# A change to a kernel

A Trainium2 kernel in raw Bass. Each change is traced through the code before it is run; then its result is given, and at the end why.

## The inputs

From the reference program:

~~~python
kernel_name = 'mk_xattn_seq_d1_seqx_r2_f32fa6'
~~~

The reference program's inputs, by name, type and shape:

~~~text
x: float32 [2, 2048, 640]
ctx_768: float32 [2, 128, 384]
L0_xattn_Wq: float32 [640, 640]
L0_xattn_Wk: float32 [384, 640]
L0_xattn_Wv: float32 [384, 640]
L0_xattn_Wq_ca: float32 [4, 640]
L0_xattn_Wk_ca: float32 [384, 640]
L0_xattn_Wv_ca: float32 [384, 640]
L0_xattn_Wout: float32 [640, 640]
L0_xattn_b_out: float32 [640]
~~~

## The kernel

This version passes the check below. Parts that the changes do not touch are left out, as marked.

~~~python
import numpy as np
import concourse.bass as bass
from concourse import mybir
from contextlib import ExitStack
F32, F32R = mybir.dt.float32, mybir.dt.float32r
ALU, ACT, AX = mybir.AluOpType, mybir.ActivationFunctionType, mybir.AxisListType
P = 128
B, S, H = 2, 2048, 640
NH, D = 8, 80
CAD = 384
NT = 4
NK = P - NT
SCALE = float(D) ** -0.5
TILES = S // P
KT = H // P
CT = CAD // P
SETS, R = 2, 4
SW = R * NK
# ... lines 19 to 27 stand in the diff
    return [(i, c) for i in range(TILES)
            for c in range(index[i * P] // P, index[i * P + P - 1] // P + 1)]
def build(nc, x, ctx_in, wq, wk, wv, wqca, wkca, wvca, wout, bout, out):
    pairs = gather_pairs()
    ctx = ExitStack()
    with ctx:
        def sb(name, shape, dt=F32):
            return ctx.enter_context(nc.sbuf_tensor(name, shape, dt))
        def sem(name):
            return ctx.enter_context(nc.semaphore(name))
        ident = sb("ident", [P, P])
        one = sb("one", [P, 1])
        headmask = sb("headmask", [P, KT, NH])
        wca = sb("wca", [P, KT, NH, NT])
        sel = sb("sel", [P, len(pairs), P])
        kv = sb("kv", [D + 1, NH, 2, P])
        wh = sb("wh", [D + 1, NH, H])
        mm_hi = sb("mm_hi", [P, KT * SETS * BANK], F32R)
        mm_lo = sb("mm_lo", [P, KT * SETS * BANK], F32R)
        wk2 = sb("wk2", [P, KT, NH, NT])
        xin = sb("xin", [P, 2, H])
        xb = sb("xb", [P, 4, R, D + 1])
        negmax = sb("negmax", [P, 2, NH])
        top = sb("top", [P, 2, NH])
        sums = sb("sums", [P, 2, NH])
        rinv = sb("rinv", [P, TILES, NH])
        gs = sb("gs", [P, 2, NH, SLOTS])
# ... lines 55 to 61 stand in the diff
        s2 = sb("s2", [P, CT * NH, NT])
        e2 = sb("e2", [P, CT * NH, NT])
        m2 = sb("m2", [P, CT * NH])
        l2 = sb("l2", [P, CT * NH])
        r2 = sb("r2", [P, CT * NH])
        p2 = sb("p2", [P, CT, NH * NT])
        p2x = sb("p2x", [P, TILES, NH, NT])
        with nc.sbuf_tensor("ex", [P, TILES, NH, NK], F32) as ex:
            pass
        with (nc.sbuf_tensor("wq_in", [P, KT, H], F32) as wq_in, nc.sbuf_tensor("wkv_in", [P, 4, CT, H], F32) as wkv_in,
              nc.sbuf_tensor("ctx_tok", [P, B, CAD], F32) as ctx_tok, nc.sbuf_tensor("ctxT", [P, CT, B, P], F32) as ctxT,
              nc.sbuf_tensor("ones_row", [1, P], F32) as ones_row, nc.sbuf_tensor("wqca_in", [NT, H], F32) as wqca_in):
            pass
        reserve_ex = sb("reserve_ex", [P, TILES * NH * NK])
        with nc.sbuf_tensor("hs1", [P, CT, NH, D], F32) as hs1:
            pass
        with nc.sbuf_tensor("e", [P, R, CAD], F32) as e:
            pass
        with nc.sbuf_tensor("kv_next", [D, NH, 2, P], F32) as kv_next:
            pass
        xT_hi = sb("xT_hi", [P, 2, KT, P], F32R)
        xT_lo = sb("xT_lo", [P, 2, KT, P], F32R)
        with nc.sbuf_tensor("gT", [P, SETS, S], F32R) as gT:
            with nc.sbuf_tensor("aTm", [P, R, CAD], F32R) as aTm:
                pass
            with nc.sbuf_tensor("ns0", [D + 1, R, CAD], F32) as ns0:
                pass
        with nc.sbuf_tensor("ns1", [D + 1, R, CAD], F32) as ns1:
            pass
        with nc.sbuf_tensor("hs1T", [P, CT, KT, P], F32) as hs1T:
            pass
        probs = sb("probs", [P, 2, NH, P])
        pT_hi = sb("pT_hi", [P, 2, NH, P], F32R)
        pT_lo = sb("pT_lo", [P, 2, NH, P], F32R)
        res = sb("res", [P, 2, H])
        PS = ctx.enter_context(nc.psum_tensor("PS", [P, 8, BANK], F32))
        def flat(first, banks=2):
            return PS[:, first:first + banks, :].rearrange("p b n -> p (b n)")
        def scores_of(u):
# ... lines 101 to 106 stand in the diff
            return half[:, R * CAD:R * CAD + 4 * R * (D + 1)].rearrange("p (k n) -> p k n", k=4)
        def mm(half):
            return half[:, :].rearrange("p (k s n) -> p k s n", k=KT, s=SETS)
        def vw(half):
# ... lines 111 to 116 stand in the diff
        ident0, ident_made = sem("ident0"), sem("ident_made")
        wca_ps, wca_made = sem("wca_ps"), sem("wca_made")
        ctx_in_s, wkv_in_s, wq_in_s, wout_in_s = sem("ctx_loaded"), [sem("wk_loaded"), sem("wv_loaded")], sem("wq_loaded"), sem("wout_loaded")
        caT_made = sem("caT_made")
        ctxT_ps, ctxT_made, as_hi, as_made = sem("ctxT_ps"), sem("ctxT_made"), sem("as_hi"), sem("as_made")
# ... lines 122 to 126 left out
        sc_ps, top_made, negmax_made, exp_made = sem("sc_ps"), sem("top_made"), sem("negmax_made"), sem("exp_made")
        gs_hi, gs_made, gT_ps, gT_made = sem("gs_hi"), sem("gs_made"), sem("gT_ps"), sem("gT_made")
        rinv_made = sem("rinv_made")
        vw_ps, vwh_made, vwl_made = sem("vw_ps"), sem("vwh_made"), sem("vwl_made")
        aT_ps, aT_made = sem("aT_ps"), sem("aT_made")
        mx_ps, mx_made, asm_hi, asm_made = sem("mx_ps"), sem("mx_made"), sem("asm_hi"), sem("asm_made")
        xb_in = [sem(f"xb_in{k}") for k in range(4)]
        xh_made, xl_made, ehi_made, elo_made, elo3_made = (sem("xh_made"), sem("xl_made"), sem("ehi_made"), sem("elo_made"),
                                                           sem("elo3_made"))
        kept, reload_in, aTm_zero, aTm_ps, aTm_made = (sem("kept"), sem("reload_in"), sem("aTm_zero"), sem("aTm_ps"),
                                                       sem("aTm_made"))
        mpart_made = sem("mpart_made")
        nsa_made, nsd_made = sem("nsa_made"), sem("nsd_made")
        gk_made, sT_ps, e_made, pv_done, eh3_made = sem("gk_made"), sem("sT_ps"), sem("e_made"), sem("pv_done"), sem("eh3_made")
# ... lines 141 to 150 left out
        def _(sp):
# ... lines 152 to 157 left out
            sp.dma_start(kv[D:D + 1, 0, 1, :], ones_row[:, :]).then_inc(stored[1], 16)
            sp.wait_ge(wqT_made, NH)
            sp.dma_start(wqT_kept, wh[0:D, :, :]).then_inc(kept, 16)
# ... lines 161 to 163 left out
            for b in range(B):
                def load_x(i, u):
                    sp.dma_start(xin[:, u, :], x_rows[bass.ds(i * P + b * S, P), :]).then_inc(x_in[u], 16)
# ... lines 167 to 170 left out
                with sp.Fori(1, TILES // 2) as ni:
                    i = ni * 2
# ... lines 173 to 175 left out
                sp.wait_ge(mm_ps, (b + 1) * KT * SETS)
                sp.wait_ge(kept, 32)
                sp.dma_start(wh[0:D, :, :], wout.rearrange("(h d) n -> d h n", d=D)).then_inc(wout_in_s, 16)
                sp.dma_start(wh[D:D + 1, 0, :], bout.rearrange("(a n) -> a n", a=1)).then_inc(wout_in_s, 16)
                for s in range(SETS):
                    def load_xb(kt, k):
                        sp.dma_start(xb[:, k, :, 0:D], x_rows[bass.ds(kt * P + b * S, P), s * R * D:(s + 1) * R * D]
# ... lines 183 to 195 left out
                if b + 1 < B:
                    sp.wait_ge(vw_ps, (b + 1) * 2 * NH)
                    sp.dma_start(wh[0:D, :, :], wqT_kept).then_inc(reload_in, 16)
                    sp.dma_start(kv[0:D], kv_kept).then_inc(reload_in, 16)
                def store(i, u):
                    sp.wait_ge(res_made, i + (b * TILES + 2))
                    sp.dma_start(out_rows[bass.ds(i * P + b * S, P), :], res[:, u, :]).then_inc(stored[u], 16)
# ... lines 203 to 213 left out
        def _(pool):
# ... lines 215 to 220 left out
            nc.gpsimd.affine_select(out=headmask[:, :, :], in_=headmask[:, :, :], compare_op=ALU.is_ge, fill=0.0, base=0,
                                    pattern=[[P, KT], [-D, NH]], channel_multiplier=1).then_inc(ident0, 1)
            pool.wait_ge(ident0, 4)
            nc.gpsimd.affine_select(out=headmask[:, :, :], in_=headmask[:, :, :], compare_op=ALU.is_gt, fill=0.0, base=D,
                                    pattern=[[-P, KT], [D, NH]], channel_multiplier=-1).then_inc(mask_made, 1)
# ... lines 226 to 230 left out
            for n, (i, c) in enumerate(pairs):
                base = (CAD - 1) * P * i - (S - 1) * P * c
                nc.gpsimd.affine_select(out=sel[:, n, :], in_=sel[:, n, :], compare_op=ALU.is_ge, fill=0.0, base=base,
                                        pattern=[[CAD - 1, P]], channel_multiplier=-(S - 1)).then_inc(sel_made, 1)
            pool.wait_ge(sel_made, 1 + len(pairs))
            for n, (i, c) in enumerate(pairs):
                base = (CAD - 1) * P * i - (S - 1) * P * c
                nc.gpsimd.affine_select(out=sel[:, n, :], in_=sel[:, n, :], compare_op=ALU.is_gt, fill=0.0,
                                        base=(S - 1) - base, pattern=[[-(CAD - 1), P]],
                                        channel_multiplier=S - 1).then_inc(sel_made, 1)
            with pool.Fori(0, B) as b:
# ... lines 242 to 244 left out
                def x_low(kt, k):
                    pool.wait_ge(xh_made, b * 2 * TILES + kt + 1)
                    nc.gpsimd.tensor_tensor(xb_half(mm_lo)[:, k, :], xb[:, k].rearrange("p r d -> p (r d)"),
                                            xb_half(mm_hi)[:, k, :].bitcast(F32), ALU.subtract).then_inc(xl_made, 1)
                def low3(kt):
                    pool.wait_ge(eh3_made, b * 2 * TILES + kt + 1)
                    nc.gpsimd.tensor_tensor(e_half(mm_lo)[:, R - 1, :], e[:, R - 1, :], e_half(mm_hi)[:, R - 1, :].bitcast(F32),
                                            ALU.subtract).then_inc(elo3_made, 1)
                pool.wait_ge(gT_made, (b + 1) * TILES)
# ... lines 254 to 256 left out
                for s in range(SETS):
                    at = s * TILES
                    def step(kt, k, first=False, last=False):
                        if not (first and s == 0 and k < 2):
                            pool.wait_ge(sT_ps, b * 128 + at * 4 + kt * 4 + (4 * k - 4))
                        if last and k >= 2:
                            if s + 1 < SETS:
                                key_stack(s + 1, k - 2, k - 2)
                        else:
                            key_stack(s, kt + (k + 2), (k + 2) % 4)
                        if not (last and k == 3 and s + 1 == SETS):
                            x_low(kt + (at + k + 1), (k + 1) % 4)
                        low3(kt + (at + k))
                    for k in range(4):
                        step(0, k, first=True)
                    with pool.Fori(1, TILES // 4 - 1) as nkt:
                        kt = nkt * 4
                        for k in range(4):
                            step(kt, k)
                    for k in range(4):
                        step(TILES - 4, k, last=True)
                pool.wait_ge(rinv_made, (b + 1) * TILES)
                pool.wait_ge(s2_ps, b + 1)
                def normalise(i, u, first=False):
# ... lines 281 to 283 left out
                    if first:
# ... lines 285 to 289 left out
                with pool.Fori(1, TILES // 2) as ni:
                    i = ni * 2
# ... lines 292 to 295 left out
        def _(act):
            for h in range(NH):
                act.wait_ge(wqT_ps, h + 1)
                nc.scalar.activation(wh[0:D, h, :], flat(2 * (h % 2))[0:D, 0:H], ACT.Copy).then_inc(wqT_made, 1)
            with act.Fori(0, B) as b:
                for n in range(KT * SETS):
                    act.wait_ge(mm_ps, b * KT * SETS + n + 1)
                    nc.scalar.activation(mm(mm_hi)[:, n // 2, n % 2, 0:SW].rearrange("p (r k) -> p r k", r=R),
                                         PS[:, n % 4, :].rearrange("p (r k) -> p r k", r=R)[:, :, 0:NK],
                                         ACT.Copy).then_inc(mmh_made, 1)
                act.wait_ge(aTm_ps, b + 1)
                act.wait_ge(aTm_zero, b + 1)
                for r in range(R):
                    nc.scalar.activation(aTm[r * SLOTS:r * SLOTS + 16, r, :], PS[r * SLOTS:r * SLOTS + 16, 2, 0:CAD],
                                         ACT.Copy).then_inc(aTm_made, 1)
                def xT(i, u, ring=True):
                    act.wait_ge(xT_ps, b * TILES + i + 1)
                    if ring:
                        act.wait_ge(sc_ps, b * TILES + i + (-1))
                    nc.scalar.activation(xT_hi[:, u].rearrange("p k n -> p (k n)"), flat(0)[:, 0:H],
                                         ACT.Copy).then_inc(xTh_made, 1)
                def soft(i, u):
                    act.wait_ge(negmax_made, b * TILES + i + 1)
                    for h in range(NH):
                        last = nc.scalar.activation(
                            ex[:, bass.ds(i, 1), h, :].rearrange("p a k -> p (a k)"),
                            scores_of(u)[:, h // R, (h % R) * NK:(h % R + 1) * NK], ACT.Exp,
                            bias=negmax[:, u, h:h + 1], scale=SCALE, accum_out=sums[:, u, h:h + 1])
                    last.then_inc(exp_made, 1)
                def g(i):
                    act.wait_ge(gT_ps, b * TILES + i + 1)
                    nc.scalar.activation(gT[:, :, bass.ds(i * P, P)], PS[:, 1, P:P + SETS * P].rearrange("p (s n) -> p s n", s=SETS),
                                         ACT.Copy).then_inc(gT_made, 1)
                xT(0, 0, False)
                xT(1, 1, False)
                xT(2, 0)
                soft(0, 0)
                g(0)
                xT(3, 1)
                soft(1, 1)
                g(1)
                with act.Fori(1, TILES // 2 - 1) as ni:
                    i = ni * 2
                    for u in range(2):
                        xT(i + (u + 2), u)
                        soft(i + u, u)
                        g(i + u)
                soft(TILES - 2, 0)
# ... lines 344 to 349 stand in the diff
                def x_high(kt, k):
# ... lines 351 to 380 stand in the diff
                                         ACT.Copy).then_inc(hT_made, 1)
                vw_high(0, 1, 2, 3)
                hT(0)
                vw_high(4, 5)
# ... lines 385 to 394 stand in the diff
                        act.wait_ge(out_ps, b * TILES + i + (-1))
                    nc.scalar.activation(pT_hi[:, u].rearrange("p h n -> p (h n)"), flat(2 * u), ACT.Copy).then_inc(pTh_made, 1)
                pT(0, 0, False)
                pT(1, 1, False)
                with act.Fori(1, TILES // 2) as ni:
                    i = ni * 2
# ... lines 401 to 403 left out
        def _(dve):
# ... lines 405 to 408 left out
            nc.vector.memset(mpart[:, :, :], 0.0).then_inc(mx_made, 1)
            nc.vector.memset(mraw[:, :, :], 0.0).then_inc(mx_made, 1)
# ... lines 411 to 414 left out
            for j in range(KT):
                last = nc.vector.tensor_tensor(wca[:, j], PS[:, 0, j * NT:(j + 1) * NT].unsqueeze(1).broadcast_to([P, NH, NT]),
# ... lines 417 to 419 left out
            nc.vector.tensor_copy(ctxT[:, :, :, :].rearrange("p c b n -> p (c b n)"), flat(4)[:, 0:B * CAD]).then_inc(ctxT_made, 1)
            dve.wait_ge(ctxT_made, 1)
            nc.vector.tensor_copy(caT[:, :, :, :], ctxT[:, :, :, NK:P].rearrange("p c b t -> p b c t")).then_inc(caT_made, 1)
            for h in range(NH):
                dve.wait_ge(kv_ps, h + 1)
                for b, to in enumerate((kv, kv_next)):
                    nc.vector.tensor_copy(to[0:D, h], PS[0:D, 4 + h % 4, :].rearrange("p (a b n) -> p a b n", a=2, b=B)[:, :, b, :])\
                        .then_inc(kv_made, 1)
            with dve.Fori(0, B) as b:
                nc.vector.memset(aTm[:, :, :].bitcast(F32), 0.0).then_inc(aTm_zero, 1)
# ... lines 430 to 436 left out
                for c in range(CT):
                    nc.vector.tensor_copy(as_half(c, 0).bitcast(F32R), ca(c)).then_inc(as_hi, 1)
                dve.wait_ge(as_hi, (b + 1) * CT)
                for c in range(CT):
                    nc.vector.tensor_tensor(as_half(c, 1).bitcast(F32R), ca(c), as_half(c, 0), ALU.subtract).then_inc(as_made, 1)
                dve.wait_ge(wca_made, 1)
                for n in range(KT * SETS):
                    j, s = n // 2, n % 2
                    ps = PS[:, n % 4, :].rearrange("p (r k) -> p r k", r=R)
                    dve.wait_ge(mmh_made, b * KT * SETS + n + 1)
                    nc.vector.tensor_tensor(mm(mm_lo)[:, j, s, 0:SW].rearrange("p (r k) -> p r k", r=R), ps[:, :, 0:NK],
                                            mm(mm_hi)[:, j, s, 0:SW].bitcast(F32).rearrange("p (r k) -> p r k", r=R), ALU.subtract)
                    nc.vector.tensor_copy(wk2[:, j, s * R:(s + 1) * R, :], ps[:, :, NK:P]).then_inc(mml_made, 1)
                for s in range(SETS):
                    nc.vector.tensor_copy(mm(mm_hi)[:, :, s, SW:BANK], wca[:, :, s * R:(s + 1) * R, :].rearrange("p k r t -> p k (r t)"))\
                        .then_inc(mml_made, 1)
                dve.wait_ge(mml_made, b * 14 + 12)
                for s in range(SETS):
                    nc.vector.tensor_tensor(mm(mm_lo)[:, :, s, SW:BANK], wca[:, :, s * R:(s + 1) * R, :].rearrange("p k r t -> p k (r t)"),
                                            mm(mm_hi)[:, :, s, SW:BANK].bitcast(F32), ALU.subtract).then_inc(mml_made, 1)
                def xT(i, u):
                    dve.wait_ge(xTh_made, b * TILES + i + 1)
                    nc.vector.tensor_tensor(xT_lo[:, u].rearrange("p k n -> p (k n)"), flat(0)[:, 0:H],
                                            xT_hi[:, u].bitcast(F32).rearrange("p k n -> p (k n)"), ALU.subtract).then_inc(xTl_made, 1)
# ... lines 461 to 464 left out
                def soft(i, u, first=False):
                    dve.wait_ge(sc_ps, b * TILES + i + 1)
                    if not first:
                        dve.wait_ge(exp_made, b * TILES + i + (-1))
                    nc.vector.tensor_reduce(top[:, u, :].rearrange("p (s r) -> p s r", s=SETS), scores_of(u)[:, :, 0:SW].rearrange("p s (r k) -> p s r k", r=R),
                                            AX.X, ALU.max).then_inc(top_made, 1)
                    if not first:
                        dve.wait_ge(gT_ps, b * TILES + i + (-1))
                    for s in range(SETS):
                        nc.vector.tensor_copy(gs_half(u, s, 0).bitcast(F32R), g_rep(u, s)).then_inc(gs_hi, 1)
                    dve.wait_ge(gs_hi, b * 2 * TILES + i * 2 + 2)
                    for s in range(SETS):
                        last = nc.vector.tensor_tensor(gs_half(u, s, 1).bitcast(F32R), g_rep(u, s), gs_half(u, s, 0), ALU.subtract)
                    last.then_inc(gs_made, 1)
                    dve.wait_ge(top_made, b * TILES + i + 1)
                    dve.wait_ge(gs_made, b * TILES + i + 1)
                    nc.vector.tensor_scalar(negmax[:, u, :], top[:, u, :], -SCALE, None, ALU.mult).then_inc(negmax_made, 1)
# ... lines 482 to 492 stand in the diff
                xT(2, 0)
                soft(0, 0, True)
                inv(0, 0)
# ... lines 496 to 525 stand in the diff
                nc.vector.tensor_scalar(as_[:, :, :, 16].bitcast(F32R), mraw[:, :, :], -1.0, None, ALU.mult).then_inc(asm_hi, 1)
# ... lines 527 to 548 stand in the diff
                    dve.wait_ge(nT_ps, b * CT + c + 1)
                    nc.vector.reciprocal(rl[:, c, :].rearrange("p (s r) -> p s r", s=SETS), ps[:, :, :, D]).then_inc(rl_made, 1)
                    dve.wait_ge(rl_made, b * CT + c + 1)
                    for s in range(SETS):
                        last = nc.vector.tensor_tensor(hs1[:, c, s * R:(s + 1) * R, :], ps[:, s, :, 0:D],
                                                       rl[:, c, s * R:(s + 1) * R].unsqueeze(2).broadcast_to([P, R, D]), ALU.mult)
                    last.then_inc(hs1_made, 1)
                vw_low(0, 1)
                value_rows(0)
                value_rows(1)
                vw_low(2, 3)
                value_rows(2)
                vw_low(4, 5, 6, 7, 8, 9)
                dve.wait_ge(s2_ps, b + 1)
                sc2 = PS[:, 0, 0:CT * NH * NT].rearrange("p (g t) -> p g t", t=NT)
# ... lines 564 to 570 stand in the diff
                nc.vector.reciprocal(r2[:, :], l2[:, :]).then_inc(r2_made, 1)
# ... lines 572 to 581 stand in the diff
                                            pT_hi[:, u].bitcast(F32).rearrange("p h n -> p (h n)"), ALU.subtract).then_inc(pTl_made, 1)
                def add_x(i, u):
                    dve.wait_ge(out_ps, b * TILES + i + 1)
                    dve.wait_ge(x_in[u], b * TILES * 16 + (TILES // 2 + 1) * 16 + (i - u) * 8)
                    dve.wait_ge(stored[u], 16 + b * (TILES // 2) * 16 + (i - u) * 8)
                    nc.vector.tensor_tensor(res[:, u, :].rearrange("p (f n) -> p f n", f=2), PS[:, 4 + 2 * u:6 + 2 * u, 0:HALF],
                                            xin[:, u, :].rearrange("p (f n) -> p f n", f=2), ALU.add).then_inc(res_made, 1)
                pT(0, 0)
                with dve.Fori(0, TILES // 2 - 1) as ni:
                    i = ni * 2
# ... lines 592 to 598 left out
        def _(pe):
            mul = nc.tensor.matmul
            pe.wait_ge(stored[0], 16)
            pe.wait_ge(ident_made, 1)
            for j in range(KT):
                last = nc.tensor.transpose(PS[:, 0, j * NT:(j + 1) * NT], wqca_in[:, j * P:(j + 1) * P], ident[0:NT, 0:NT])
# ... lines 605 to 607 left out
            for h in range(NH):
                if h >= 2:
                    pe.wait_ge(wqT_made, h - 1)
                for j in range(KT):
                    last = nc.tensor.transpose(flat(2 * (h % 2))[0:D, j * P:(j + 1) * P], wq_in[:, j, h * D:(h + 1) * D], ident[:, :])
                last.then_inc(wqT_ps, 1)
            pe.wait_ge(ctx_in_s, 16)
            for c in range(CT):
# ... lines 616 to 620 left out
            for h in range(NH):
                if h >= 4:
                    pe.wait_ge(kv_made, 2 * (h - 3))
                for a in range(2):
                    pe.wait_ge(wkv_in_s[a], 32)
                    ps = PS[0:D, 4 + h % 4, a * B * P:(a + 1) * B * P].rearrange("p (b n) -> p b n", b=B)
                    for w, t0, t1 in ((2 * a, 0, NK), (2 * a + 1, NK, P)):
                        for c in range(CT):
                            last = mul(ps[:, :, t0:t1], wkv_in[:, w, c, h * D:(h + 1) * D], ctxT[:, c, :, t0:t1],
                                       start=(c == 0), stop=(c == CT - 1))
# ... lines 631 to 634 left out
            with pe.Fori(0, B) as b:
                pe.wait_ge(reload_in, 16 + b * 32)
                for n in range(KT * SETS):
                    if n >= 4:
                        pe.wait_ge(mml_made, b * 14 + n - 3)
                    for r in range(R):
                        h = (n % 2) * R + r
                        last = mul(PS[:, n % 4, r * P:(r + 1) * P], wh[0:D, h, (n // 2) * P:(n // 2 + 1) * P], kv[0:D, h, 0, :],
# ... lines 643 to 645 left out
                pe.wait_ge(as_made, (b + 1) * CT)
                for c in range(CT):
                    last = nc.tensor.transpose(PS[:, 2, c * P:(c + 1) * P], as_[:, c, 0:R, :].rearrange("p r n -> p (r n)"), ident[:, :])
                last.then_inc(aTm_ps, 1)
                def xT(i, u, first=False):
                    pe.wait_ge(x_in[u], b * TILES * 16 + (i - u) * 8 + 16)
                    if not first:
                        pe.wait_ge(gT_made, b * TILES + i + (-2))
# ... lines 654 to 674 stand in the diff
                                last = mul(scores_of(u)[:, s, :], l[:, u, j, :], mm(rr)[:, j, s, :],
                                           start=(j == 0 and n == 0), stop=(j == KT - 1 and n == 2))
                                done += 1
                                if g and done == 20:
# ... lines 679 to 689 stand in the diff
                    pe.wait_ge(gs_made, b * TILES + i + 1)
                    for s in range(SETS):
                        last = nc.tensor.transpose(PS[:, 1, P + s * P:P + (s + 1) * P],
                                                   gs[:, u, s * R:(s + 1) * R, :].rearrange("p r n -> p (r n)"), ident[:, :])
                    last.then_inc(gT_ps, 1)
                xT(0, 0, True)
                pe.wait_ge(xTl_made, b * TILES + 1)
                xT(1, 1, True)
                step(0, 0, False, True, False)
# ... lines 699 to 733 stand in the diff
                        pe.wait_ge(gk_made, b * 2 * TILES + s * TILES + kt + 1)
                    mul(PS[:, 4 + r, 0:CAD], gk[r * SLOTS:r * SLOTS + 18, k, :], aT[r * SLOTS:r * SLOTS + 18, s, :],
                        start=True, stop=True).then_inc(sT_ps, 1)
                def pv(s, kt, k, r, start=False, stop=False):
                    if r == 0:
                        pe.wait_ge(xl_made, b * 2 * TILES + s * TILES + kt + 1)
                    if r < R - 1:
                        pe.wait_ge(elo_made, b * 96 + s * 48 + kt * 3 + (r + 1))
                    else:
                        pe.wait_ge(elo3_made, b * 2 * TILES + s * TILES + kt + 1)
                    for n, (xx, ee) in enumerate(((mm_hi, mm_hi), (mm_lo, mm_hi), (mm_hi, mm_lo))):
                        last = mul(PS[0:D + 1, r, 0:CAD], xb_half(xx)[:, k, r * (D + 1):(r + 1) * (D + 1)], e_half(ee)[:, r, :],
# ... lines 746 to 749 left out
                for s in range(SETS):
# ... lines 751 to 759 left out
                    with pe.Fori(1, TILES // 4 - 1) as nkt:
# ... lines 761 to 765 left out
                    for k in range(4):
                        for r in range(R):
                            pv(s, TILES - 4 + k, k, r, stop=(k == 3))
                            if k < 3:
# ... lines 770 to 783 stand in the diff
                        last = nc.tensor.transpose(PS[:, (0, 2, 0)[c] + h // R, at:at + D + 1], nsum_of(h)[:, c * P:(c + 1) * P],
                                                   ident[0:D + 1, 0:D + 1])
                    last.then_inc(nT_ps, 1)
                def values_T(c):
                    pe.wait_ge(hs1_made, b * CT + c + 1)
                    for j in range(KT):
# ... lines 790 to 796 stand in the diff
                sums_T(0)
                sums_T(1)
                vw_product(2, 3)
                pe.wait_ge(hs1_made, b * CT + 1)
                sums_T(2)
                values_T(0)
                vw_product(4, 5)
                values_T(1)
                vw_product(6, 7)
                pe.wait_ge(hT_made, b * CT + 1)
                values_T(2)
                vw_product(8, 9)
                for c in range(CT):
                    pe.wait_ge(hT_made, b * CT + c + 1)
                    for j in range(KT):
# ... lines 812 to 825 stand in the diff
                        pe.wait_ge(pTl_made, b * TILES + i + (-1))
                    for h in range(NH):
                        last = nc.tensor.transpose(flat(2 * u)[:, h * P:(h + 1) * P], probs[:, u, h, :], ident[:, :])
                    last.then_inc(pT_ps, 1)
                def output(i, u, first=False):
                    pe.wait_ge(pTl_made, b * TILES + i + 1)
                    if not first:
                        pe.wait_ge(res_made, 1 + b * TILES + i + (-1))
                    for h in range(NH):
                        for n, (l, rr) in enumerate(((pT_hi, mm_hi), (pT_hi, mm_lo), (pT_lo, mm_hi))):
                            for f in range(2):
                                last = mul(PS[:, 4 + 2 * u + f, 0:HALF], l[:, u, h, :], vw(rr)[:, h, f, :],
# ... lines 838 to 842 left out
                pe.wait_ge(vwl_made, (b + 1) * 2 * NH)
# ... lines 844 to 846 left out
                with pe.Fori(1, TILES // 2 - 1) as ni:
                    i = ni * 2
# ... lines 849 to 856 left out
def kernel(**inputs):
# ... lines 858 to 865 left out
    args.append(nc.dram_tensor("out_0", (B, S, H), F32, kind="ExternalOutput").ap())
# ... lines 867 to 869 left out
~~~

## The check

Each version is built for the chip and then run in the instruction-level simulator with its race detector on. The run must end, and the outputs must be finite and agree with the reference within bounds. A version can fail by a data race, a semaphore race, a deadlock, NaN or inf, wrong values, a read of memory that it has not written, or a refusal by the build. The simulator fills memory that was never written with NaN and refuses most reads of bytes that still belong to an earlier tile.

## Change 1, to the kernel above

~~~diff
--- before.py
+++ after.py
@@ -19,9 +19,11 @@
 BANK = 512
 SLOTS = 32
 HALF = H // 2
-CHUNKS = 6
+CHUNKS = TILES // 2
 UNITS = CT * NH // 2
-MXB = (CHUNKS + 1) * UNITS
+HALVES = (range(UNITS // 2), range(UNITS // 2, UNITS))
+VW_ORDER = [12, 13, 14, 15] + list(range(12))
+MXB = CHUNKS * UNITS
 def gather_pairs():
     index = np.linspace(0, CAD - 1, S).astype(np.int64)
     assert (index == (np.arange(S) * (CAD - 1)) // (S - 1)).all()
@@ -55,7 +57,7 @@
         as_ = sb("as_", [P, CT, NH, SLOTS])
         aT = sb("aT", [P, SETS, CAD], F32R)
         gk = sb("gk", [P, 4, P], F32R)
-        mpart = sb("mpart", [P, CHUNKS + 1, CT * NH])
+        mpart = sb("mpart", [P, CHUNKS, CT * NH])
         mraw = sb("mraw", [P, CT, NH])
         caT = sb("caT", [P, B, CT, NT])
         rl = sb("rl", [P, CT, NH])
@@ -101,6 +103,7 @@
             return PS[:, 4 + 2 * u:6 + 2 * u, :]
         def g_of(u):
             return scores_of(u)[:, :, SW:SW + R * NT].rearrange("p s (r t) -> p s r t", r=R)
+        assert R * CAD + 4 * R * (D + 1) <= 12 * HALF
         def e_half(half):
             return half[:, 0:R * CAD].rearrange("p (r n) -> p r n", r=R)
         def xb_half(half):
@@ -111,6 +114,8 @@
             return half[:, :].rearrange("p (h f n) -> p h f n", h=NH, f=2)
         def nsum_of(h):
             return (ns0, ns1)[h // R][:, h % R, :]
+        def vw_bank(n):
+            return {14: 2, 15: 3}.get(n, 6 + n % 2)
         wqT_kept = nc.dram_tensor("wqT_kept", (D, NH, H), F32, kind="Internal").ap()
         kv_kept = nc.dram_tensor("kv_kept", (D, NH, 2, P), F32, kind="Internal").ap()
         sel_made, mask_made, gs_set = sem("sel_made"), sem("mask_made"), sem("gs_set")
@@ -344,6 +349,11 @@
                 g(TILES - 2)
                 g(TILES - 1)
                 soft(TILES - 1, 1)
+                def vw_high(*ns):
+                    for n in ns:
+                        act.wait_ge(vw_ps, b * 2 * NH + VW_ORDER.index(n) + 1)
+                        nc.scalar.activation(vw(mm_hi)[:, n // 2, n % 2, :], PS[:, vw_bank(n), 0:HALF], ACT.Copy).then_inc(vwh_made, 1)
+                vw_high(12, 13)
                 for s in range(SETS):
                     act.wait_ge(aT_ps, b * SETS + 1 + s)
                     nc.scalar.activation(aT[:, s, :], PS[:, s, 0:CAD], ACT.Copy).then_inc(aT_made, 1)
@@ -351,30 +361,26 @@
                     act.wait_ge(xb_in[k], b * 128 + (kt - k) * 4 + 16)
                     nc.scalar.activation(xb_half(mm_hi)[:, k, :], xb[:, k].rearrange("p r d -> p (r d)"), ACT.Copy)\
                         .then_inc(xh_made, 1)
-                def key_exps(kt):
+                def key_exps(kt, after=None):
                     for r in range(R):
                         act.wait_ge(sT_ps, b * 128 + kt * 4 + (r + 1))
                         nc.scalar.activation(e[:, r, :], PS[:, 4 + r, 0:CAD], ACT.Exp, scale=SCALE).then_inc(e_made, 1)
+                        if r == 1 and after is not None:
+                            x_high(kt + 1, after)
                     nc.scalar.activation(e_half(mm_hi)[:, R - 1, :], PS[:, 3 + R, 0:CAD], ACT.Exp, scale=SCALE).then_inc(eh3_made, 1)
+                vw_high(14, 15)
                 x_high(0, 0)
                 for s in range(SETS):
                     at = s * TILES
                     with act.Fori(0, TILES // 4 - 1) as nkt:
                         kt = nkt * 4
                         for k in range(4):
-                            x_high(kt + (at + k + 1), (k + 1) % 4)
-                            key_exps(kt + (at + k))
+                            key_exps(kt + (at + k), (k + 1) % 4)
                     for k in range(4):
-                        if k < 3 or s + 1 < SETS:
-                            x_high(at + TILES - 3 + k, (k + 1) % 4)
-                        key_exps(at + TILES - 4 + k)
+                        key_exps(at + TILES - 4 + k, (k + 1) % 4 if k < 3 or s + 1 < SETS else None)
                     for r in (0, 2):
                         act.wait_ge(pv_done, b * 128 + s * 64 + (61 + r))
                         nc.scalar.activation(nsum_of(s * R + r), PS[0:D + 1, r, 0:CAD], ACT.Copy).then_inc(nsa_made, 1)
-                def vw_high(*ns):
-                    for n in ns:
-                        act.wait_ge(vw_ps, b * 2 * NH + n + 1)
-                        nc.scalar.activation(vw(mm_hi)[:, n // 2, n % 2, :], PS[:, 6 + n % 2, 0:HALF], ACT.Copy).then_inc(vwh_made, 1)
                 def hT(c):
                     act.wait_ge(hT_ps, b * CT + c + 1)
                     nc.scalar.activation(hs1T[:, c].rearrange("p k n -> p (k n)"), flat((4, 2, 4)[c])[:, 0:H],
@@ -385,10 +391,10 @@
                 hT(1)
                 vw_high(6, 7)
                 hT(2)
-                vw_high(8, 9, 10, 11)
+                vw_high(8, 9)
                 act.wait_ge(s2_made, b + 1)
                 nc.scalar.activation(e2[:, :, :], s2[:, :, :], ACT.Exp, scale=SCALE).then_inc(e2_made, 1)
-                vw_high(12, 13, 14, 15)
+                vw_high(10, 11)
                 def pT(i, u, ring=True):
                     act.wait_ge(pT_ps, b * TILES + i + 1)
                     if ring:
@@ -482,11 +488,12 @@
                 def inv(i, u):
                     dve.wait_ge(exp_made, b * TILES + i + 1)
                     nc.vector.reciprocal(rinv[:, bass.ds(i, 1), :].rearrange("p a h -> p (a h)"), sums[:, u, :]).then_inc(rinv_made, 1)
-                def units(chunk, half):
-                    for p in range(half * UNITS // 2, (half + 1) * UNITS // 2):
+                def units(chunk, ps, banks=2):
+                    for p in ps:
                         dve.wait_ge(mx_ps, b * MXB + chunk * UNITS + p + 1)
                         nc.vector.tensor_reduce(mpart[:, bass.ds(chunk, 1), 2 * p:2 * p + 2].rearrange("p a n -> p (a n)"),
-                                                PS[:, 2 + p % 2, :].rearrange("p (h n) -> p h n", h=2), AX.X, ALU.max).then_inc(mx_made, 1)
+                                                PS[:, 2 + p % banks, :].rearrange("p (h n) -> p h n", h=2), AX.X, ALU.max)\
+                            .then_inc(mx_made, 1)
                 dve.wait_ge(mx_made, 2)
                 xT(0, 0)
                 xT(1, 1)
@@ -496,30 +503,20 @@
                 xT(3, 1)
                 soft(1, 1, True)
                 inv(1, 1)
-                xT(4, 0)
-                soft(2, 0)
-                inv(2, 0)
-                with dve.Fori(2, TILES // 2 - 1) as ni:
-                    i = ni * 2
+                with dve.Fori(1, TILES // 2 - 1) as ni:
+                    i = ni * 2 + 1
                     for u in range(2):
-                        xT(i + (u + 1), 1 - u)
-                        soft(i + (u - 1), 1 - u)
-                        units(ni + (-2), u)
-                        inv(i + (u - 1), 1 - u)
-                xT(TILES - 1, 1)
-                soft(TILES - 3, 1)
-                units(CHUNKS - 1, 0)
-                inv(TILES - 3, 1)
+                        xT(i + (u + 1), u)
+                        soft(i + (u - 1), u)
+                        units(ni + (-1), HALVES[u])
+                        inv(i + (u - 1), u)
                 soft(TILES - 2, 0)
-                units(CHUNKS - 1, 1)
+                units(CHUNKS - 2, range(UNITS))
                 inv(TILES - 2, 0)
                 soft(TILES - 1, 1)
-                for p in range(UNITS):
-                    dve.wait_ge(mx_ps, b * MXB + CHUNKS * UNITS + p + 1)
-                    nc.vector.tensor_reduce(mpart[:, CHUNKS, 2 * p:2 * p + 2], PS[:, 2 + 2 * (p % 3):4 + 2 * (p % 3), :],
-                                            AX.X, ALU.max).then_inc(mx_made, 1)
+                units(CHUNKS - 1, range(UNITS), 4)
                 inv(TILES - 1, 1)
-                dve.wait_ge(mx_made, 2 + (b + 1) * MXB)
+                dve.wait_ge(mx_made, (b + 1) * MXB + 2)
                 nc.vector.tensor_reduce(mraw[:, :, :].rearrange("p c h -> p (c h)"), mpart[:, :, :].rearrange("p k n -> p n k"),
                                         AX.X, ALU.max).then_inc(mpart_made, 1)
                 dve.wait_ge(mpart_made, b + 1)
@@ -527,22 +524,30 @@
                 dve.wait_ge(asm_hi, b + 1)
                 nc.vector.scalar_tensor_tensor(as_[:, :, :, 17].bitcast(F32R), mraw[:, :, :], -1.0, as_[:, :, :, 16],
                                                ALU.mult, ALU.subtract).then_inc(asm_made, 1)
+                def vw_low(*ns):
+                    for n in ns:
+                        dve.wait_ge(vwh_made, b * 2 * NH + VW_ORDER.index(n) + 1)
+                        nc.vector.tensor_tensor(vw(mm_lo)[:, n // 2, n % 2, :], PS[:, vw_bank(n), 0:HALF],
+                                                vw(mm_hi)[:, n // 2, n % 2, :].bitcast(F32), ALU.subtract).then_inc(vwl_made, 1)
+                vw_low(12, 13, 14, 15)
                 for s in range(SETS):
+                    def high(kt, r):
+                        dve.wait_ge(e_made, b * 128 + s * 64 + kt * 4 + (r + 1))
+                        nc.vector.tensor_copy(e_half(mm_hi)[:, r, :], e[:, r, :]).then_inc(ehi_made, 1)
+                    def low(kt, r):
+                        dve.wait_ge(ehi_made, b * 96 + s * 48 + kt * 3 + (r + 1))
+                        nc.vector.tensor_tensor(e_half(mm_lo)[:, r, :], e[:, r, :], e_half(mm_hi)[:, r, :].bitcast(F32),
+                                                ALU.subtract).then_inc(elo_made, 1)
                     with dve.Fori(0, TILES) as kt:
-                        for r in range(R - 1):
-                            dve.wait_ge(e_made, b * 128 + s * 64 + kt * 4 + (r + 1))
-                            nc.vector.tensor_copy(e_half(mm_hi)[:, r, :], e[:, r, :]).then_inc(ehi_made, 1)
-                            dve.wait_ge(ehi_made, b * 96 + s * 48 + kt * 3 + (r + 1))
-                            nc.vector.tensor_tensor(e_half(mm_lo)[:, r, :], e[:, r, :], e_half(mm_hi)[:, r, :].bitcast(F32),
-                                                    ALU.subtract).then_inc(elo_made, 1)
+                        high(kt, 0)
+                        low(kt, 0)
+                        high(kt, 1)
+                        high(kt, 2)
+                        low(kt, 1)
+                        low(kt, 2)
                     for r in (1, 3):
                         dve.wait_ge(pv_done, b * 128 + s * 64 + (61 + r))
                         nc.vector.tensor_copy(nsum_of(s * R + r), PS[0:D + 1, r, 0:CAD]).then_inc(nsd_made, 1)
-                def vw_low(*ns):
-                    for n in ns:
-                        dve.wait_ge(vwh_made, b * 2 * NH + n + 1)
-                        nc.vector.tensor_tensor(vw(mm_lo)[:, n // 2, n % 2, :], PS[:, 6 + n % 2, 0:HALF],
-                                                vw(mm_hi)[:, n // 2, n % 2, :].bitcast(F32), ALU.subtract).then_inc(vwl_made, 1)
                 def value_rows(c):
                     at = (0, 2, 0)[c]
                     ps = PS[:, at:at + 2, 0:R * (D + 1)].rearrange("p s (r d) -> p s r d", r=R)
@@ -564,7 +569,6 @@
                 nc.vector.tensor_reduce(m2[:, :], sc2, AX.X, ALU.max).then_inc(m2_made, 1)
                 dve.wait_ge(m2_made, b + 1)
                 nc.vector.tensor_tensor(s2[:, :, :], sc2, m2[:, :].unsqueeze(2).broadcast_to([P, CT * NH, NT]), ALU.subtract).then_inc(s2_made, 1)
-                vw_low(10, 11)
                 dve.wait_ge(e2_made, b + 1)
                 nc.vector.tensor_reduce(l2[:, :], e2[:, :, :], AX.X, ALU.add).then_inc(l2_made, 1)
                 dve.wait_ge(l2_made, b + 1)
@@ -572,10 +576,9 @@
                 dve.wait_ge(r2_made, b + 1)
                 nc.vector.tensor_tensor(p2[:, :, :].rearrange("p c (h t) -> p (c h) t", t=NT), e2[:, :, :],
                                         r2[:, :].unsqueeze(2).broadcast_to([P, CT * NH, NT]), ALU.mult).then_inc(p2_made, 1)
-                vw_low(12, 13)
+                vw_low(10, 11)
                 dve.wait_ge(p2x_ps, b + 1)
                 nc.vector.tensor_copy(p2x[:, :, :, :].rearrange("p i h t -> p (i h t)"), PS[:, 1, :]).then_inc(p2x_made, 1)
-                vw_low(14, 15)
                 def pT(i, u):
                     dve.wait_ge(pTh_made, b * TILES + i + 1)
                     nc.vector.tensor_tensor(pT_lo[:, u].rearrange("p h n -> p (h n)"), flat(2 * u),
@@ -654,21 +657,22 @@
                     for j in range(KT):
                         last = nc.tensor.transpose(flat(0)[:, j * P:(j + 1) * P], xin[:, u, j * P:(j + 1) * P], ident[:, :])
                     last.then_inc(xT_ps, 1)
-                def pair_scores(chunk, p):
-                    pe.wait_ge(mx_made, b * MXB + chunk * UNITS + (p + 1))
+                def pair_scores(chunk, p, banks=2):
+                    pe.wait_ge(mx_made, b * MXB + chunk * UNITS + max(min(p, 1) + 1, p + 3 - banks))
                     c, h = 2 * p // NH, 2 * p % NH
                     for k in range(2):
-                        last = mul(PS[:, 2 + p % 2, k * 2 * P:(k + 1) * 2 * P], aTm[:, (h + k) % R, c * P:(c + 1) * P],
+                        last = mul(PS[:, 2 + p % banks, k * 2 * P:(k + 1) * 2 * P], aTm[:, (h + k) % R, c * P:(c + 1) * P],
                                    gT[:, h // R, bass.ds(chunk * 2 * P, 2 * P)], start=True, stop=True)
                     last.then_inc(mx_ps, 1)
-                def step(i, u, next_x=True, first=False, g=True, g_first=False, chunk=None):
+                def step(i, u, next_x=True, first=False, g=True, g_first=False, chunk=None, pairs=(), spaced=3):
                     if next_x:
                         xT(i + 1, 1 - u)
                     pe.wait_ge(xTl_made, b * TILES + i + 1)
                     if not first:
                         pe.wait_ge(exp_made, b * TILES + i + (-1))
                     done = 0
-                    p = u * UNITS // 2
+                    todo = list(pairs)
+                    at = 31 - spaced * len(todo)
                     for j in range(KT):
                         for n, (l, rr) in enumerate(((xT_hi, mm_hi), (xT_hi, mm_lo), (xT_lo, mm_hi))):
                             for s in range(SETS):
@@ -679,11 +683,10 @@
                                     if next_x:
                                         pe.wait_ge(xTl_made, b * TILES + i + 2)
                                     g_stack(i + (-1), 1 - u, first=g_first)
-                                if chunk is not None and done >= 14 and (done - 14) % 3 == 0 and done < 30:
-                                    pair_scores(chunk, p)
-                                    p += 1
+                                if todo and done >= at and (done - at) % spaced == 0:
+                                    pair_scores(chunk, todo.pop(0))
                     last.then_inc(sc_ps, 1)
-                    assert chunk is None or p == (u + 1) * UNITS // 2
+                    assert not todo
                 def g_stack(i, u, first=False):
                     if not first:
                         pe.wait_ge(gT_made, b * TILES + i)
@@ -699,35 +702,37 @@
                 pe.wait_ge(xTl_made, b * TILES + 2)
                 xT(2, 0, True)
                 step(1, 1, False, True, g_first=True)
+                pe.wait_ge(aTm_made, (b + 1) * R)
                 step(2, 0)
-                pe.wait_ge(aTm_made, (b + 1) * R)
-                step(3, 1)
-                with pe.Fori(2, TILES // 2 - 1) as ni:
-                    i = ni * 2
+                with pe.Fori(1, TILES // 2 - 1) as ni:
+                    i = ni * 2 + 1
                     for u in range(2):
-                        step(i + u, u, chunk=ni + (-2))
-                step(TILES - 2, 0, chunk=CHUNKS - 1)
-                step(TILES - 1, 1, next_x=False, chunk=CHUNKS - 1)
+                        step(i + u, 1 - u, chunk=ni + (-1), pairs=HALVES[u])
+                pe.wait_ge(gT_made, (b + 1) * TILES - 2)
+                step(TILES - 1, 1, next_x=False, chunk=CHUNKS - 2, pairs=range(UNITS), spaced=2)
                 g_stack(TILES - 1, 1)
                 pe.wait_ge(gT_made, (b + 1) * TILES)
+                pe.wait_ge(exp_made, (b + 1) * TILES - 1)
                 for p in range(UNITS):
-                    if p == 0:
-                        pe.wait_ge(mx_made, 2 + b * MXB + CHUNKS * UNITS)
-                    elif p == 2:
-                        pe.wait_ge(exp_made, (b + 1) * TILES)
-                    elif p >= 3:
-                        pe.wait_ge(mx_made, b * MXB + CHUNKS * UNITS + p)
-                    c, h = 2 * p // NH, 2 * p % NH
-                    for k in range(2):
-                        last = mul(PS[:, 2 + 2 * (p % 3) + k, :], aTm[:, (h + k) % R, c * P:(c + 1) * P],
-                                   gT[:, h // R, S - BANK:S], start=True, stop=True)
-                    last.then_inc(mx_ps, 1)
+                    pair_scores(CHUNKS - 1, p, 4)
+                def vw_product(*ns):
+                    for n in ns:
+                        h, f = n // 2, n % 2
+                        if VW_ORDER.index(n) >= 2:
+                            pe.wait_ge(vwl_made, b * 2 * NH + VW_ORDER.index(n) - 1)
+                        rows = D + 1 if h == 0 else D
+                        mul(PS[:, vw_bank(n), 0:HALF], kv[0:rows, h, 1, :], wh[0:rows, h, f * HALF:(f + 1) * HALF],
+                            start=True, stop=True).then_inc(vw_ps, 1)
+                pe.wait_ge(wout_in_s, (b + 1) * 32)
+                pe.wait_ge(exp_made, (b + 1) * TILES)
+                vw_product(12, 13)
                 pe.wait_ge(asm_made, b + 1)
                 for s in range(SETS):
                     for c in range(CT):
                         last = nc.tensor.transpose(PS[:, s, c * P:(c + 1) * P],
                                                    as_[:, c, s * R:(s + 1) * R, :].rearrange("p r n -> p (r n)"), ident[:, :])
                     last.then_inc(aT_ps, 1)
+                vw_product(14, 15)
                 pe.wait_ge(aT_made, (b + 1) * SETS)
                 def sT(s, kt, k, r):
                     if r == 0:
@@ -770,14 +775,6 @@
                                 sT(s, TILES - 3 + k, k + 1, r)
                             elif s + 1 < SETS:
                                 sT(s + 1, 0, 0, r)
-                def vw_product(*ns):
-                    for n in ns:
-                        h, f = n // 2, n % 2
-                        if n >= 2:
-                            pe.wait_ge(vwl_made, b * 2 * NH + n - 1)
-                        rows = D + 1 if h == 0 else D
-                        mul(PS[:, 6 + n % 2, 0:HALF], kv[0:rows, h, 1, :], wh[0:rows, h, f * HALF:(f + 1) * HALF],
-                            start=True, stop=True).then_inc(vw_ps, 1)
                 def sums_T(c):
                     for h in range(NH):
                         at = (h % R) * (D + 1)
@@ -790,7 +787,6 @@
                         last = nc.tensor.transpose(flat((4, 2, 4)[c])[:, j * P:(j + 1) * P],
                                                    hs1[:, c].rearrange("p h d -> p (h d)")[:, j * P:(j + 1) * P], ident[:, :])
                     last.then_inc(hT_ps, 1)
-                pe.wait_ge(wout_in_s, (b + 1) * 32)
                 vw_product(0, 1)
                 pe.wait_ge(nsa_made, (b + 1) * R)
                 pe.wait_ge(nsd_made, (b + 1) * R)
@@ -812,14 +808,13 @@
                         last = mul(PS[:, 0, c * 32:(c + 1) * 32], hs1T[:, c, j, :], wk2[:, j].rearrange("p h t -> p (h t)"),
                                    start=(j == 0), stop=(j == KT - 1))
                 last.then_inc(s2_ps, 1)
-                vw_product(10, 11, 12)
+                vw_product(10, 11)
                 pe.wait_ge(sel_made, 1 + 2 * len(pairs))
                 pe.wait_ge(p2_made, b + 1)
                 for n, (i, c) in enumerate(pairs):
                     last = mul(PS[:, 1, i * 32:(i + 1) * 32], sel[:, n, :], p2[:, c, :],
                                start=(n == 0 or pairs[n - 1][0] != i), stop=(n + 1 == len(pairs) or pairs[n + 1][0] != i))
                 last.then_inc(p2x_ps, 1)
-                vw_product(13, 14, 15)
                 def pT(i, u, first=False):
                     pe.wait_ge(probs_made, b * TILES + i + 1)
                     if not first:
~~~

### Trace

**Step 1, hunks in order.**
- Constants: CHUNKS 6→8, MXB 84→96, new HALVES, new VW_ORDER.
- `mpart` grows to 8 rows.
- An assert on the e/xb area; `vw_bank` sends 14→bank 2, 15→bank 3, the rest to 6/7.
- ACT: `vw_high(12,13)` before the aT copies, `vw_high(14,15)` after; `x_high` moves inside `key_exps`; the late list shortens.
- DVE: `units` takes a range and a bank count; the soft loop starts at tile 2; the 512-column tail becomes chunk 7; `vw_low(12..15)` comes early; highs and lows are interleaved; the late lists shorten.
- PE: `pair_scores` and `step` get parameters; loop from tile 3; chunk 7 on banks 2..5; vw products 12..15 early.

**Step 2, space.** Bytes per partition, in declaration order: 91,300 through `sums`; 102,052 through `gk`; `mpart` 768 gives 102,820; 106,596 through `p2x`; `reserve_ex` 63,488 gives 170,084; xT pair 180,324; probs and pT 204,900; `res` 210,020. `sel` has 18 pairs, since only tiles 5 and 10 cross a 128 boundary. The Trainium skill's SBUF page gives about 208 KiB, 212,992. Growth is 96 bytes and about 2,800 remain, so it fits; the gT scope peaks at 202,852.

**Step 3, unit placement in `step`.** There are 5·3·2 = 30 matmuls. Six pairs at spacing 3: `at` = 13, fired at 13,16,…,28. Twelve at spacing 2: `at` = 7, fired at 7,…,29. `assert not todo` holds in both cases.

**Step 4, does gT exist when a chunk reads it?** First trip ni=1, i=3: chunk 0 needs tiles 0,1. `xT(4)` waits `gT_made >= 2`. Middle ni=3, i=7: chunk 2 needs 4,5; `xT(8)` waits 6. Last ni=6, i=13: chunk 5 needs 10,11; `xT(14)` waits 12. Step 15 has no xT, but `pe.wait_ge(gT_made, (b + 1) * TILES - 2)` gives tiles 12,13 for chunk 6. Chunk 7 follows `gT_made` 16. `aTm_made` is waited before step 2, which also frees bank 2 from the aTm transposes.

**Step 5, bank reuse among units.** With two banks the wait is base+p+1. Two memsets are included in `mx_made`, so units through p-2 are done, exactly the bank's last reader. With four banks, chunk 7 (base 84): p=0 waits 85, so 83 units are done, the last being chunk 6 unit 10 on bank 2. p=1 waits 86, so unit 11 on bank 3 is done. p=2,3 use banks 4,5, the scores of tile 14; `exp_made` 15 was waited, and that exp followed `negmax_made`, itself after the top and gs reads. p=4 waits 87, so unit 0 is done; p=11 waits 94, so unit 7 is done. At b=1 the base is 96, matching 8·12, and the final wait 98 then 194 matches. Every mpart row 0..7 is written before mraw.

**Step 6, can PE and DVE lock?** Step 3: pairs 0,1,2 come before `g_stack(2)` at done 20, and pair 2 needs unit 0. DVE runs `xT(4), soft(2), units(0, 0..5)`; `soft(2)` needs only step 2 and yields `gs_made` 3 before the units. Step 4: pairs 6..11 with `xT(5), soft(3)` likewise. Step 15: seven pairs precede `g_stack(14)`; DVE's `soft(14)` needs `sc_ps` 15 and is before `units(6)`. Then `soft(15)` needs `gT_ps` 15, supplied by `g_stack(14)`, and `g_stack(15)` needs `gs_made` 16 from it. ACT's `soft(14), g(14), g(15), soft(15)` matches. `units(7)` follows `soft(15)`. No cycle appears. `inv(i)` still precedes `soft(i+2)`, protecting `sums`.

**Step 7, early products 12,13.** `exp_made` 16 frees banks 6,7, and `wout_in_s` guards wh. SP's wout load waits for `mm_ps` and `kept`, after the x loads; lines 167 to 175 are left out, so their waits cannot be checked. kv row D is needed only for head 0, which remains late. Do the results overwrite live data? n=12 starts at element 3840, while e and xb end at 1536+1296 = 2832. The score matrices under it were last read by step 15, before these products on PE; matmuls complete in program order, and ACT waits `vw_ps`. mm_lo is written only after `vwh_made`. The ranges are disjoint from Pool's x_low and ACT's x_high.

**Step 8, products 14,15 on banks 2,3.** Their old readers, `units(7)`, precede `asm_made`. Indices 2 and 3 wait `vwl_made` 1 and 2, so lows 12,13 are done; that also frees banks 6,7 for `sT`. ACT: aT copies, then highs 14,15. DVE lows 14,15 wait those. Could `pv` write bank 2 or 3 too early? `pv` r=0 waits `elo_made` 1, whose DVE instruction is queued after `vw_low(15)`; the skill's PSUM page calls VectorE's queue strict FIFO, and its VectorE page says the next op starts only after the pipe empties. Hence the reads are over. Banks 0,1 are free by `aT_made`.

**Step 9, remaining vw order.** ACT highs run 12,13,14,15,0,…,11, the VW_ORDER counts 1..16; the lows do too. Product 0 (index 4) waits 3, product 2 (index 6) waits 5, meaning low 0 on bank 6 is done; product 11 waits 14, low 9. Highs 10,11 follow e2; lows 10,11 follow p2, all of which need only `s2_ps`, issued before product 10. p2x then needs `p2_made`. No wait is circular, and `output` waits all 16 lows.

**Step 10, `x_high` inside `key_exps`.** Tile kt+1, slot (k+1)%4: the same pairs as before, later. At kt=0 ACT does exps 0,1, then x_high(1). Pool's x_low(1) precedes low3(0); PE's pv(0,3) needs low3(0), but x_high(1) needs only sT(0,0..1). At kt, sT(kt,1) follows pv(kt-1,1), which needs Pool's x_low(kt-1) and DVE's lows of kt-1, already available. Last trip s=1, k=3 passes None, as Pool's skip of x_low.

**Step 11, DVE interleave.** `ehi` counts 1,2,3 are issued before low 1 and low 2 wait for 2 and 3; `elo` still counts r=0,1,2. high(kt,2) needs exp 2, hence sT(kt,2), which follows pv(kt-1,2), not pv(kt,1). The WAR on `e_half[r]` is closed by the same sT order. No lock results.

**Step 12, weighing.** The riskiest new access is `pv` into banks 2 and 3 after lows 14,15; the `elo_made` wait in `pv` with DVE order closes it. Next is the early write of columns 3840..5119, closed by `act.wait_ge(vw_ps, ...)`. Left-out SP waits remain a small residue. The forecast is a pass.

Verdict before the run: it passes the check (chance of passing: 88 in 100).

### Result

The version passed the check.

## Why change 1 passed

A near version failed with a data race:

~~~text
RaceCondition: Single-core race (core 0)
READ(gT) without proper synchronization with prior op WRITE(gT) which is Activation instruction #164, but this READ is only synchronized with Activation instructions through #163.
Prior Instruction I-1334 : ACT Activation out=[dt.float32r@gT_set:R[Activation_tmp_1332][[4096, 128], [2048, 2], [1, 128]]] in=[dt.float32@PS_set+640:[[4096, 128], [1, 256]], 0, 1, 0] func=ActivationFunctionType.Copy  update:S[gT_made]++1
[cut]
~~~

From that version to this one:

~~~diff
--- before.py
+++ after.py
@@ -709,4 +709,5 @@
                     for u in range(2):
                         step(i + u, 1 - u, chunk=ni + (-1), pairs=HALVES[u])
+                pe.wait_ge(gT_made, (b + 1) * TILES - 2)
                 step(TILES - 1, 1, next_x=False, chunk=CHUNKS - 2, pairs=range(UNITS), spaced=2)
                 g_stack(TILES - 1, 1)
~~~

The easiest place to break is the last scoring step. `step(TILES - 1, 1, next_x=False, ...)` skips `xT`, whose `gT_made` wait covers the chunk in every looped step. Chunk 6 reads gT columns 1536 to 1791, tiles 12 and 13, and its first pair is issued after 7 matmuls; `g_stack(14, ...)`, which waits for 14, comes only after 20. The previous waits, in `xT(15)` and `g_stack(13)`, reach only 13, so tiles 0 to 12. `pe.wait_ge(gT_made, (b + 1) * TILES - 2)` asks for 14 and covers tile 13.

The near version differs by that line alone. Step 15's `exp_made` wait of 14 orders PE after `soft(13)`. For b=0, ACT has then issued 8 wqT copies, 10 mm copies, 4 aTm copies, 16 `xT`, 112 exps and 13 `g`: 163. `g(13)` is #164, exactly the write the message leaves unordered. The reader is likely the matmul in chunk 6's first pair; the cut message does not name it. The rule, from code and message: the preceding exp's increment does not cover an ACT write queued behind it.

The trace in hindsight. The forecast was right. Step 4 decided it and named the protecting wait. False words:
- Step 1, "the 512-column tail becomes chunk 7": its columns, 1536 to 2047, become chunks 6 and 7, 256 columns each.
- Step 6, "`soft(15)` needs `gT_ps` 15, supplied by `g_stack(14)`": its wait is 14, supplied by `g_stack(13)`. "`soft(2)` needs only step 2": it also waits `exp_made` 1 and `gT_ps` 1.
- Step 8, "the next op starts only after the pipe empties": the VectorE page adds that an op that is not held starts earlier.
- Step 9, "need only `s2_ps`": highs 10,11 also need products 10,11, up to `vw_ps` 16.
- Step 10, "needs only sT(0,0..1)": `x_high` also waits `xb_in`.

Steps 7 and 10 rested partly on left-out SP and PE lines. The pass settles the lock and PSUM-reuse doubts for the simulator only; the chip was not run.

To carry over. When a pipelined loop's reads move into a peeled last step that skips the next load, check which wait inside that skipped load covered the data. Count the producer's increments up to the last tile read before the first read is issued.
